# A change to a kernel

A Trainium2 kernel in raw Bass. Each change is traced through the code before it is run; then its result is given, and at the end why.

## The inputs

From the reference program:

~~~python
kernel_name = 'mk_xattn_ffn_d2_seqx_r8_f35d84'
~~~

The reference program's inputs, by name, type and shape:

~~~text
x: float32 [32, 128, 128]
ctx_1024: float32 [32, 77, 128]
L0_xattn_Wq: float32 [128, 128]
L0_xattn_bq: float32 [128]
L0_xattn_Wk: float32 [128, 128]
L0_xattn_bk: float32 [128]
L0_xattn_Wv: float32 [128, 128]
L0_xattn_bv: float32 [128]
L0_xattn_Wo: float32 [128, 128]
L0_xattn_bo: float32 [128]
L0_ffn_Wg: float32 [128, 16]
L0_ffn_w1: float32 [16, 128, 512]
L0_ffn_w2: float32 [16, 512, 128]
L1_ffn_W_up: float32 [512, 128]
L1_ffn_W_down: float32 [128, 512]
L1_ffn_W_q: float32 [512, 128]
L1_ffn_keys: float32 [4, 64, 2, 64]
L1_ffn_down_embed: float32 [512, 128]
L1_ffn_up_embed: float32 [512, 128]
~~~

## The kernel

This version passes the check below. Parts that the changes do not touch are left out, as marked.

~~~python
from contextlib import ExitStack
import numpy as np
import concourse.bass as bass
from concourse import mybir
F32 = mybir.dt.float32
BF16 = mybir.dt.bfloat16
U32 = mybir.dt.uint32
ALU = mybir.AluOpType
ACT = mybir.ActivationFunctionType
AXX = mybir.AxisListType.X
P = 128
D = 128
NT = 32
BT = 4
TT = 2 * BT
NB = NT // BT
NI = NB // 2
TK = 77
HEADS_A = 16
DH = D // HEADS_A
KJ = TK // HEADS_A
KA = KJ * HEADS_A
NE = 16
CAP = NT * P // NE
# ... lines 25 to 27 left out
HP = 4
NK = 64
# ... lines 30 to 37 left out
EPS = 1e-5
MASKED = -1e30
DUMP = NT * P
class Steps:
    def __init__(self, eng, sem):
        self.eng, self.sem, self.n = eng, sem, 0
    def turn(self):
        self.eng.sem_clear(self.sem)
        self.n = 0
    def mark(self, ins):
        ins.then_inc(self.sem, 1)
        self.n += 1
        return self.n
    def need(self, n):
        self.eng.wait_ge(self.sem, n)
    def __call__(self, ins):
        self.need(self.mark(ins))
def program(nc, a):
    with ExitStack() as ctx:
        def sb(name, shape, dt=F32):
            return ctx.enter_context(nc.sbuf_tensor(f"{name}_sb", shape, dt))
        def sem(name):
            return ctx.enter_context(nc.semaphore(name))
        bank = [ctx.enter_context(nc.psum_tensor(f"bank{n}", [P, 512], F32)) for n in range(8)]
        two = range(2)
        x_all = sb("x_all", [P, NT, D])
        ctx_nat = sb("ctx_nat", [TK, NT, D])
        ctx_t = sb("ctx_t", [P, NT, TK])
        ident = sb("ident", [P, P])
        head_mask = sb("head_mask", [P, KA])
        before = sb("before", [P, P], BF16)
        ones_bf = sb("ones_bf", [P, P], BF16)
        causal = sb("causal", [P, TK])
# ... lines 71 to 77 stand in the diff
        vv = [arena[:, p, :].rearrange("p (h w) -> p h w", h=HP) for p in two]
        pp = [arena[:, 2 + p, :].rearrange("p (h w) -> p h w", h=HP) for p in two]
        zeros = arena[:, 2, 0:1024]
        he = [arena[:, 0, p * FC * CAP:(p + 1) * FC * CAP].rearrange("p (c s) -> p c s", c=FC) for p in two]
        xe = [arena[:, 1, b * CAP:(b + 1) * CAP].rearrange("p (s d) -> p s d", s=2) for b in range(NBUF)]
        xe_t = [arena[:, 1, (NBUF + p) * CAP:(NBUF + p + 1) * CAP] for p in two]
        ye = [arena[:, 1, (NBUF + 2 + p) * CAP:(NBUF + 3 + p) * CAP].rearrange("p (s d) -> p s d", s=2) for p in two]
        xh_t = [arena[:, 3, p * BT * P:(p + 1) * BT * P].rearrange("p (b t) -> p b t", b=BT) for p in two]
        wq = sb("wq", [P, D])
        wk_t = sb("wk_t", [P, D])
        wv_t = sb("wv_t", [P, D])
        wo_t = sb("wo_t", [P, D])
# ... lines 90 to 99 stand in the diff
        up_e = sb("up_e", [P, FC, D])
        wq1 = sb("wq1", [P, HP, D])
        keys1 = sb("keys1", [P, HP, NK])
# ... lines 103 to 107 left out
        mv, mv2 = sb("mv", [P, TT, 2]), sb("mv2", [P, TT, 2])
        ve, rstd, nb, ve2, rstd2, nb2 = (sb(n, [P, TT]) for n in "ve rstd nb ve2 rstd2 nb2".split())
        xn = [sb(f"xn{p}", [P, BT, D]) for p in two]
        xn_t = [sb(f"xn_t{p}", [P, BT, P]) for p in two]
# ... lines 112 to 122 stand in the diff
        lexp = sb("lexp", [P, TT, NE])
        lsum = sb("lsum", [P, TT])
        e_less = sb("e_less", [P, TT])
        onehot = sb("onehot", [P, TT, NE], BF16)
        oh_sums = sb("oh_sums", [P, BT, NE], BF16)
        carry = sb("carry", [P, NE], BF16)
        place = sb("place", [P, TT, NE])
        loc = sb("loc", [P, TT])
        valid = sb("valid", [P, TT])
        row_f = sb("row_f", [P, TT])
        scatter_row = [sb(f"scatter_row{n}", [P, TT], U32) for n in two]
        w1 = [sb(f"w1_{b}", [P, F]) for b in range(NBUF)]
        w2 = [sb(f"w2_{b}", [P, FC, D]) for b in range(NBUF)]
        made_row = sb("made_row", [P, NT], U32)
        yg = [sb(f"yg{p}", [P, BT, D]) for p in two]
# ... lines 138 to 141 left out
        cbias, cscale, cve2, cve3, crstd, cnb = ([sb(f"{n}{p}", [P, BT]) for p in two] for n in "cbias cscale cve2 cve3 crstd cnb".split())
        cbn2, cbn3 = ([sb(f"{n}{p}", [P, BT, 6]) for p in two] for n in "cbn2 cbn3".split())
        cmv2, cmv3 = ([sb(f"{n}{p}", [P, BT, 2]) for p in two] for n in "cmv2 cmv3".split())
# ... lines 145 to 150 left out
        made_x = picked_all[:, :, :].rearrange("p o w -> p (o w)")[:, 0:NT * D].rearrange("p (n d) -> p n d", n=NT)
# ... lines 152 to 159 left out
        wts_kv, wts_a, wts_d, wts_z, ctx_in = map(sem, "wts_kv wts_a wts_d wts_z ctx_in".split())
        held = sem("held")
        consts, pool_steps, dve_steps, act_steps = sem("consts"), sem("pool_steps"), sem("dve_steps"), sem("act_steps")
        x_in = [sem(f"x_in{p}") for p in two]
        zeroed = sem("zeroed")
# ... lines 165 to 174 stand in the diff
        xet_mm, xet_ready, h_mm, h_lo, h_hi, y_mm, y_ready = map(sem, "xet_mm xet_ready h_mm h_lo h_hi y_mm y_ready".split())
        y_out = [sem(f"y_out{p}") for p in two]
        made_row_ready = sem("made_row_ready")
        gathered = [sem(f"gathered{n}") for n in range(NB)]
        cc_mm, cc_ready = sem("cc_mm"), sem("cc_ready")
        (x2_ready, cstat2_ready, crstd2_ready, cstat3_ready, crstd3_ready, cxnt_mm, cxnt_ready, csc_mm, cmax_ready, cbias_ready, cexp_ready, cpt_mm,
         cpt_ready, co_mm, x3_ready, croot3_ready) = map(sem, (
            "x2_ready cstat2_ready crstd2_ready cstat3_ready crstd3_ready cxnt_mm cxnt_ready csc_mm cmax_ready cbias_ready cexp_ready cpt_mm "
            "cpt_ready co_mm x3_ready croot3_ready").split())
        (down_mm, xt3_mm, xt3_ready, cxh_ready, sim_mm, sim_ready, score_mm, up_mm, h1_ready, near_ready, vv_ready,
         best_ready, own_ready, bexp_ready, norm_ready, pp_ready, picked_ready, weighed, silu_ready, tail_ready, wt_mm,
         out_mm, x4_ready) = map(sem, (
            "down_mm xt3_mm xt3_ready cxh_ready sim_mm sim_ready score_mm up_mm h1_ready near_ready vv_ready "
            "best_ready own_ready bexp_ready norm_ready pp_ready picked_ready weighed silu_ready tail_ready wt_mm "
            "out_mm x4_ready").split())
        xt_in = [sem(f"xt_in{p}") for p in two]
        wt_ready = [sem(f"wt_ready{p}") for p in two]
# ... lines 192 to 197 left out
        stored = [sem(f"stored{p}") for p in two]
# ... lines 199 to 215 left out
        def _(sp):
# ... lines 217 to 227 left out
            sp.dma_start(keys1[:, :, :], a["keys"]).then_inc(wts_z, 16)
# ... lines 229 to 236 left out
            for n in two:
                for p in two:
                    sp.wait_ge(scattered[n][p], 16 * BT * (NI // 2))
# ... lines 240 to 244 left out
            def experts(i, more):
                for b in range(NBUF):
# ... lines 247 to 252 left out
                    if more:
# ... lines 254 to 256 left out
            with sp.Fori(0, NE // NBUF - 1) as i:
                experts(i, True)
            experts(NE // NBUF - 1, False)
# ... lines 260 to 282 left out
        def _(pool):
            step = Steps(pool, pool_steps)
            step(pool.memset(ident[:, :], 0.0))
            step(pool.affine_select(out=ident[:, :], in_=ident[:, :], compare_op=ALU.not_equal, fill=1.0, base=0,
                                    pattern=[[-1, P]], channel_multiplier=1))
            hm = head_mask[:, :].rearrange("p (j h) -> p j h", j=KJ)
            step(pool.memset(head_mask[:, :], 1.0))
            step(pool.affine_select(out=hm, in_=hm, compare_op=ALU.is_ge, fill=0.0, base=0,
# ... lines 291 to 297 stand in the diff
            pool.nop().then_inc(consts, 1)
            step(pool.memset(before[:, :], 1.0))
            step(pool.affine_select(out=before[:, :], in_=before[:, :], compare_op=ALU.is_ge, fill=0.0, base=-1,
# ... lines 301 to 303 left out
            step(pool.affine_select(out=causal[:, :], in_=causal[:, :], compare_op=ALU.is_ge, fill=MASKED, base=0,
                                    pattern=[[-1, TK]], channel_multiplier=1))
            step(pool.iota(expert_less[:, :], [[1, NE]], -NE, 0, True))
# ... lines 307 to 326 stand in the diff
                pool.wait_ge(oh_ready, i + 1)
                step(pool.tensor_tensor(oh_sums[:, :, :], onehot[:, 0:BT, :], onehot[:, BT:TT, :], ALU.add))
                step(pool.tensor_tensor(oh_sums[:, 0:2, :], oh_sums[:, 0:2, :], oh_sums[:, 2:4, :], ALU.add))
                step(pool.tensor_tensor(oh_sums[:, 0, :], oh_sums[:, 0, :], oh_sums[:, 1, :], ALU.add))
                pool.wait_ge(loc_mm, i + 1)
# ... lines 332 to 341 stand in the diff
                step(pool.tensor_tensor(row_f[:, :], row_f[:, :], dump_row[:, tiles], ALU.add))
                if i >= 2:
                    for p in two:
                        pool.wait_ge(scattered[i % 2][p], 16 * BT * (i // 2))
                pool.tensor_copy(scatter_row[i % 2][:, :], row_f[:, :]).then_inc(rows_ready, 1)
            def scatters(i, p):
                pool.wait_ge(xh_ready, 2 * i + p + 1)
                hold(pool, rows_ready, i + 1)
                for t in range(BT):
# ... lines 351 to 371 stand in the diff
                for n in range(g * BT, g * BT + BT):
                    pool.indirect_dma_start(out=made_x[:, n, :], out_offset=None, in_=a["made"],
                                            in_offset=bass.IndirectOffsetOnAxis(ap=made_row[:, n:n + 1], axis=0)
                                            ).then_inc(gathered[g], 16)
            def biases3(g):
# ... lines 377 to 380 left out
                step(pool.tensor_tensor(cnb[p][:, :], cmv3[p][:, :, 0], crstd[p][:, :], ALU.mult))
                pool.tensor_scalar(cnb[p][:, :], cnb[p][:, :], -1.0, None, ALU.mult).then_inc(crstd3_ready, 1)
            for p in two:
                pool.wait_ge(y_out[p], 16 + 16 * (NE // 2))
# ... lines 385 to 393 left out
            def sums(i, p):
                pool.wait_ge(near_ready, 2 * i + p + 1)
                pool.tensor_tensor(vv[p][:, 0:HP - 1, 0:DENSE].rearrange("p h (i j) -> p h i j", i=XI),
                                   near[p][:, 0:HP - 1, 2 * TOP:3 * TOP].unsqueeze(3).broadcast_to([P, HP - 1, XI, NK]),
                                   sim_y[p][:, :, :].unsqueeze(2).broadcast_to([P, HP - 1, XI, NK]),
                                   ALU.add).then_inc(vv_ready, 1)
            def weigh(i, p):
                pool.wait_ge(pp_ready, 2 * i + p + 1)
                pool.wait_ge(picked_ready, 1 + 2 * i + p + 1)
                pool.tensor_tensor(pp[p][:, :, :], pp[p][:, :, :], picked[p][:, :, :], ALU.mult).then_inc(weighed, 1)
# ... lines 404 to 409 left out
        def _(act):
            begin(act, (*wt_ready, xet_ready, h1_ready))
            for t, name in ((wk_t, "wk_t"), (wv_t, "wv_t")):
                act.dma_start(t[:, :], a[name]).then_inc(wts_kv, 16)
            for t, src in ((bk[:, :], a["bk"].rearrange("(e o) -> e o", o=1)), (bv[:, :], a["bv"].rearrange("(e o) -> e o", o=1))):
# ... lines 415 to 421 stand in the diff
            def normalise(first, dst, scale, bias, done):
                for t in range(BT):
# ... lines 424 to 431 stand in the diff
            def tokens_out(i, p):
                act.wait_ge(xnt_mm, 2 * i + p + 1)
                if i:
                    act.wait_ge(sc_mm, 2 * (i - 1) + p + 1)
                copy(xnt_ready, xn_t[p][:, :, :], bank[2 + p][:, :].rearrange("p (b t) -> p b t", b=BT))
            def keys_out(i, p):
# ... lines 438 to 440 left out
                copy(g_ready, gk[p][:, :, :], bank[p][:, 0:BT * KA].rearrange("p (b k) -> p b k", b=BT))
            def exps(i, p):
                act.wait_ge(shift_ready, 2 * i + p + 1)
                act.activation(attn[p][:, :, :], attn[p][:, :, :], ACT.Exp, scale=DH ** -0.5).then_inc(exp_ready, 1)
            def probabilities_out(i, p):
# ... lines 446 to 452 stand in the diff
                    act.wait_ge(lg_mm, 2 * (i - 1) + p + 1)
                copy(xht_ready, xh_t[p], bank[6][:, :].rearrange("p (b t) -> p b t", b=BT))
            def slot_rows(i, p):
                act.wait_ge(rstd2_ready, i + 1)
                if i >= 2:
                    act.wait_ge(scattered[i % 2][p], 16 * BT * (i // 2))
                normalise(i * TT + p * BT, rows_of[i % 2][p], rstd2[:, p * BT:p * BT + BT], nb2[:, p * BT:p * BT + BT], xh_ready)
            def choice_exps(i):
                act.wait_ge(lshift_ready, i + 1)
                act.activation(lexp[:, :, :], lexp[:, :, :], ACT.Exp).then_inc(lexp_ready, 1)
            def turn(i, j, more):
                exps(i, 0)
                if j is not None:
# ... lines 466 to 471 stand in the diff
                    normalised(i + 1, 0)
                    normalised(i + 1, 1)
                attended_out(i, 1)
                if j is not None:
                    choice_exps(j)
# ... lines 477 to 490 stand in the diff
                turn(i, i - 1 if i else None, i + 1 < NI)
            slot_rows(NI - 1, 1)
            choice_exps(NI - 1)
            for n, (lo, hi) in enumerate(pieces):
                act.wait_ge(cc_mm, n + 1)
                copy(cc_ready, ctx_row[:, lo:hi], bank[(0, 2, 3, 4, 6)[n]][:, 0:hi - lo])
            with act.Fori(0, NE // NBUF) as i:
                def slots_out(b):
                    act.wait_ge(h_mm, 1 + NBUF * i + max(b - 1, 0))
                    act.wait_ge(xet_mm, 1 + NBUF * i + b + 1)
                    copy(xet_ready, xe_t[b % 2][:, :], bank[b % 2][:, 0:CAP])
# ... lines 502 to 511 left out
                        slots_out(b + 2)
            def tokens_out(g):
                act.wait_ge(cxnt_mm, g + 1)
# ... lines 515 to 521 stand in the diff
                step(act.activation(cve2[p][:, :], cmv2[p][:, :, 1], ACT.Ln, bias=eps_d[:, 0:1], scale=float(D)))
                if g >= 2:
                    act.wait_ge(cbias_ready, g - 1)
                act.activation(cscale[p][:, :], cve2[p][:, :], ACT.Exp, scale=-0.5).then_inc(crstd2_ready, 1)
            def roots3(g):
                p = g % 2
                act.wait_ge(cstat3_ready, g + 1)
                step(act.activation(cve3[p][:, :], cmv3[p][:, :, 1], ACT.Ln, bias=eps1[:, 0:1]))
                if g >= 2:
                    act.wait_ge(crstd3_ready, g - 1)
                act.activation(crstd[p][:, :], cve3[p][:, :], ACT.Exp, scale=-0.5).then_inc(croot3_ready, 1)
            def exps(g):
# ... lines 534 to 538 left out
                for t in range(BT):
                    ins = act.activation(sc[p][:, t, :], sc[p][:, t, :], ACT.Exp, bias=cbias[p][:, t:t + 1],
                                         scale=cscale[p][:, t:t + 1], accum_out=csum[p][:, t:t + 1])
                ins.then_inc(cexp_ready, 1)
            def probabilities_out(g):
# ... lines 544 to 546 left out
                copy(cpt_ready, p_t[g % 2][:, :, :], bank[4 * (g % 2) + 2][0:TK, :].rearrange("p (b t) -> p b t", b=BT))
# ... lines 548 to 552 left out
            def last_tokens_out(g):
                act.wait_ge(xt3_mm, g + 1)
                copy(xt3_ready, x3_t[:, g * BT:g * BT + BT, :],
                     bank[4 * (g % 2) + 3][:, :].rearrange("p (b t) -> p b t", b=BT))
            act.preload_act_table_set("natural_log_exp_and_others")
            tokens_out(0)
            roots2(0)
# ... lines 560 to 588 left out
            def best_exps(i):
                for p in two:
                    act.wait_ge(best_ready, 1 + 2 * i + p + 1)
                    act.activation(bexp[p][:, :, :], best[p][:, :, :], ACT.Exp).then_inc(bexp_ready, 1)
            def exps(i, p):
# ... lines 594 to 598 left out
                act.activation(pp[p][:, :, :], vv[p][:, :, :], ACT.Exp).then_inc(pp_ready, 1)
# ... lines 600 to 608 left out
            def turn(i, j, more):
# ... lines 610 to 616 left out
                if more:
# ... lines 618 to 621 left out
                if more:
# ... lines 623 to 639 left out
        def _(pe):
            begin(pe, (xet_mm, h_mm, y_mm, up_mm))
            pe.wait_ge(consts, 1)
            def tile(i, p, t):
                return x_all[:, i * TT + p * BT + t, :]
            def keys_values(i, p):
                blk = slice(i * TT + p * BT, i * TT + p * BT + BT)
# ... lines 647 to 649 left out
                kv = bank[p][:, :].rearrange("p (v b k) -> p v b k", v=2, b=BT)
                pe.matmul(kv[:, 0], wk_t[:, :], ctx_t[:, blk, 0:KA], start=True, stop=True)
                pe.matmul(kv[:, 1], wv_t[:, :], ctx_t[:, blk, 0:KA], start=True, stop=True).then_inc(kv_mm, 1)
# ... lines 653 to 664 stand in the diff
                if i:
                    pe.wait_ge(shift_ready, 2 * (i - 1) + p + 1)
                for t in range(BT):
                    ins = pe.transpose(bank[2 + p][:, t * P:(t + 1) * P], xn[p][:, t, :], ident[:, :])
                ins.then_inc(xnt_mm, 1)
# ... lines 670 to 694 stand in the diff
                if 2 * i + p:
                    pe.wait_ge(xht_ready, 2 * i + p)
                for t in range(BT):
                    ins = pe.transpose(bank[6][:, t * P:(t + 1) * P], tile(i, p, t), ident[:, :])
# ... lines 699 to 705 stand in the diff
                    ins = pe.matmul(bank[7][:, (p * BT + t) * NE:(p * BT + t + 1) * NE], xh_t[p][:, t, :], wg_c[:, :],
                                    start=True, stop=True)
                ins.then_inc(lg_mm, 1)
            def places(i):
                o = bank[7][:, 256:256 + TT * NE]
                pe.wait_ge(oh_ready, i + 1)
                pe.matmul(o, before[:, :], onehot[:, :, :], start=True, stop=False)
                for t in range(TT - 1):
                    left = TT - 1 - t
                    pe.matmul(o[:, (t + 1) * NE:].rearrange("p (b e) -> p b e", b=left), ones_bf[:, :],
                              onehot[:, t:t + 1, :].broadcast_to([P, left, NE]), start=False, stop=False)
                if i:
                    pe.wait_ge(carry_ready, i)
                pe.matmul(o.rearrange("p (b e) -> p b e", b=TT), ones_bf[:, :],
                          carry[:, :].unsqueeze(1).broadcast_to([P, TT, NE]), start=False, stop=True).then_inc(loc_mm, 1)
# ... lines 721 to 723 left out
            pe.wait_ge(consts, 2)
            pe.wait_ge(wts_a, 16 * 5)
            pe.matmul(bank[7][:, 0:NE], centre[:, :], wg[:, :], start=True, stop=True).then_inc(wg_mm, 1)
# ... lines 727 to 730 left out
            def turn(i, j, more):
# ... lines 732 to 739 left out
                if more:
# ... lines 741 to 773 left out
            pe.wait_ge(loc_read, NI)
# ... lines 775 to 807 left out
            pe.wait_ge(y_ready, 1 + NE)
# ... lines 809 to 868 left out
            def keys(i):
# ... lines 870 to 902 left out
            def turn(i, j, more):
# ... lines 904 to 906 left out
                if more:
                    keys(i + 1)
# ... lines 909 to 911 left out
                for p in two:
                    down(i, p)
                    if more:
# ... lines 915 to 917 left out
            keys(FIRST)
# ... lines 919 to 928 left out
            for p in two:
                back(NT // 2 - 1, p, more=False)
# ... lines 931 to 933 left out
        def _(dve):
            begin(dve, (y_ready, x4_ready, best_ready, picked_ready))
            step = Steps(dve, dve_steps)
            def own_tile(i, p, t):
                return x_all[:, i * TT + p * BT + t, :]
            def own_statistics(i, p, bn, mv, done):
# ... lines 940 to 942 left out
                for t in range(BT):
                    ins = dve.bn_aggr(mv[:, p * BT + t, :], bn[:, p * BT + t, :])
# ... lines 945 to 951 stand in the diff
                dve.wait_ge(kv_mm, 2 * i + p + 1)
                if i:
# ... lines 954 to 956 left out
                for v, (dst, bias, done) in enumerate(((km, bk, km_ready), (vm, bv, vm_ready))):
                    dve.scalar_tensor_tensor(out=dst[p][:, :, :], in0=kv[:, v], scalar=bias[:, 0:1],
                                             in1=head_mask[:, :].unsqueeze(1).broadcast_to([P, BT, KA]),
                                             op0=ALU.add, op1=ALU.mult).then_inc(done, 1)
            def values(i, p):
# ... lines 962 to 970 stand in the diff
                if i:
                    dve.wait_ge(at_mm, 2 * (i - 1) + p + 1)
                s = bank[2 + p][:, 0:BT * KA].rearrange("p (b j h) -> p b j h", b=BT, j=KJ)
                m = smax[p][:, :].rearrange("p (b h) -> p b h", b=BT)
                step(dve.tensor_reduce(m, s.rearrange("p b j h -> p b h j"), AXX, ALU.max))
                dve.tensor_tensor(attn[p][:, :, :].rearrange("p b (j h) -> p b j h", j=KJ), s,
                                  m.unsqueeze(2).broadcast_to([P, BT, KJ, HEADS_A]), ALU.subtract).then_inc(shift_ready, 1)
            def divide(i, p):
                dve.wait_ge(exp_ready, 2 * i + p + 1)
                s = attn[p][:, :, :].rearrange("p b (j h) -> p b j h", j=KJ)
                m = ssum[p][:, :].rearrange("p (b h) -> p b h", b=BT)
                step(dve.tensor_reduce(m, s.rearrange("p b j h -> p b h j"), AXX, ALU.add))
                step(dve.reciprocal(ssum[p][:, :], ssum[p][:, :]))
                dve.tensor_tensor(s, s, m.unsqueeze(2).broadcast_to([P, BT, KJ, HEADS_A]), ALU.mult).then_inc(attn_ready, 1)
            def add_attention(i, p):
                blk = x_all[:, i * TT + p * BT:i * TT + p * BT + BT, :]
                dve.wait_ge(o_mm, 2 * i + p + 1)
                dve.tensor_tensor(blk, blk, bank[4 + p][:, :].rearrange("p (b d) -> p b d", b=BT), ALU.add).then_inc(x1_ready, 1)
            def statistics2(i, p):
                if i:
                    dve.wait_ge(rstd2_ready, i)
                hold(dve, x1_ready, 2 * i + p + 1)
                own_statistics(i, p, bn2, mv2, stat2_ready)
            def choices(i):
                lg = bank[7][:, 0:TT * NE].rearrange("p (b e) -> p b e", b=TT)
                numbers = expert_less[:, :].unsqueeze(1).broadcast_to([P, TT, NE])
                dve.wait_ge(lg_mm, 2 * i + 2)
                if i:
                    dve.wait_ge(carry_ready, i)
                    dve.wait_ge(rows_ready, i)
                step(dve.tensor_reduce(lmax[:, :], lg, AXX, ALU.max))
                step(dve.tensor_tensor(logit[:, :, :], lg, lmax[:, :].unsqueeze(2).broadcast_to([P, TT, NE]), ALU.subtract))
                step(dve.scalar_tensor_tensor(out=place[:, :, :], in0=logit[:, :, :], scalar=0.0, in1=numbers,
                                              op0=ALU.is_ge, op1=ALU.mult))
                step(dve.tensor_reduce(e_less[:, :], place[:, :, :], AXX, ALU.min))
# ... lines 1006 to 1012 stand in the diff
                                  ALU.mult).then_inc(lshift_ready, 1)
            def locations(i):
                dve.wait_ge(loc_mm, i + 1)
                dve.wait_ge(oh_ready, i + 1)
                if i:
                    dve.wait_ge(rows_ready, i)
                dve.tensor_tensor(place[:, :, :], onehot[:, :, :],
                                  bank[7][:, 256:256 + TT * NE].rearrange("p (b e) -> p b e", b=TT),
                                  ALU.mult).then_inc(loc_read, 1)
                dve.wait_ge(loc_read, i + 1)
                dve.tensor_reduce(loc[:, :], place[:, :, :], AXX, ALU.add).then_inc(loc_ready, 1)
            def gates(i):
                dve.wait_ge(lexp_ready, i + 1)
                step(dve.tensor_reduce(lsum[:, :], lexp[:, :, :], AXX, ALU.add))
                step(dve.reciprocal(lsum[:, :], lsum[:, :]))
                dve.wait_ge(rows_ready, i + 1)
                step(dve.tensor_tensor(gate[:, i * TT:i * TT + TT], lsum[:, :], valid[:, :], ALU.mult))
            def turn(i, j, more):
# ... lines 1031 to 1036 left out
                if more:
                    statistics1(i + 1, 0)
# ... lines 1039 to 1042 left out
                if more:
                    keys_values(i + 1, 0)
                add_attention(i, 1)
                if more:
                    keys_values(i + 1, 1)
                statistics2(i, 1)
                if i + 2 < NI:
                    statistics1(i + 2, 1)
# ... lines 1051 to 1065 stand in the diff
            statistics1(1, 1)
# ... lines 1067 to 1072 stand in the diff
                made = bank[1 + 4 * r][:, 0:HP * NK].rearrange("p (c k) -> p c k", c=HP)
                dve.tensor_copy(put[:, 0:2, 0:NK - XI], made[:, 0:2, XI:NK])
                dve.tensor_copy(put[:, 0:2, NK - XI:NK], made[:, 0:2, 0:XI])
                dve.tensor_copy(put[:, 2:4], made[:, 2:4]).then_inc(z_ready, 1)
            gates(NI - 1)
            with dve.Fori(0, NE // NBUF) as i:
# ... lines 1079 to 1083 left out
                def rows_out(b):
                    dve.wait_ge(y_mm, 1 + NBUF * i + b + 1)
                    dve.wait_ge(y_out[b % 2], 16 + 32 * i + 16 * (b // 2))
                    dve.tensor_copy(ye[b % 2][:, :, :], bank[6 + b % 2][:, 0:CAP].rearrange("p (s d) -> p s d", s=2)
# ... lines 1088 to 1097 left out
            def combine(g):
                dve.wait_ge(gathered[g], 16 * BT)
                for n in range(g * BT, g * BT + BT):
                    ins = dve.scalar_tensor_tensor(out=tile(n), in0=made_x[:, n, :], scalar=gate[:, n:n + 1],
                                                   in1=tile(n), op0=ALU.mult, op1=ALU.add)
                ins.then_inc(x2_ready, 1)
            def statistics(g, bn, mv, done):
# ... lines 1105 to 1108 left out
                for t in range(BT):
                    ins = dve.bn_aggr(mv[p][:, t, :], bn[p][:, t, :])
                ins.then_inc(done, 1)
# ... lines 1112 to 1121 left out
            def maximum(g):
# ... lines 1123 to 1128 left out
                dve.tensor_reduce(cmax[p][:, :], sc[p][:, :, :], AXX, ALU.max, negate=True).then_inc(cmax_ready, 1)
            def biases(g):
# ... lines 1131 to 1133 left out
                dve.tensor_tensor(cbias[p][:, :], cmax[p][:, :], cscale[p][:, :], ALU.mult).then_inc(cbias_ready, 1)
# ... lines 1135 to 1182 left out
            def own_sums(i, p):
                dve.wait_ge(near_ready, 2 * i + p + 1)
                dve.tensor_tensor(vv[p][:, HP - 1, 0:DENSE].rearrange("p (i j) -> p i j", i=XI),
                                  near[p][:, HP - 1, 2 * TOP:3 * TOP].unsqueeze(2).broadcast_to([P, XI, NK]),
                                  sims(p)[:, 1, HP - 1, :].unsqueeze(1).broadcast_to([P, XI, NK]),
                                  ALU.add).then_inc(own_ready, 1)
# ... lines 1189 to 1220 left out
            def result(j, p):
                dve.wait_ge(out_mm, 2 * j + p + 1)
                xs = x_all[:, bass.ds(2 * j + p, 1), :].rearrange("p o d -> p (o d)")
                dve.tensor_tensor(xs, xs, bank[4 * p + 3][:, 0:D], ALU.add).then_inc(x4_ready, 1)
# ... lines 1225 to 1258 left out
def kernel(**inputs):
# ... lines 1260 to 1262 left out
    keys = i["L1_ffn_keys"].transpose(2, 0, 3, 1)
    keys = keys.reshape(2, HP // 2, 2 * NK, NK).reshape(HP, P, NK).transpose(1, 0, 2)
# ... lines 1265 to 1280 left out
~~~

## The check

Each version is built for the chip and then run in the instruction-level simulator with its race detector on. The run must end, and the outputs must be finite and agree with the reference within bounds. A version can fail by a data race, a semaphore race, a deadlock, NaN or inf, wrong values, a read of memory that it has not written, or a refusal by the build. The simulator fills memory that was never written with NaN and refuses most reads of bytes that still belong to an earlier tile.

## Change 1, to the kernel above

~~~diff
--- before.py
+++ after.py
@@ -71,7 +71,6 @@
         expert_less = sb("expert_less", [P, NE])
         centre = sb("centre", [P, P])
         dump_row = sb("dump_row", [P, NT])
-        minus_half = sb("minus_half", [P, TT])
         eps1 = sb("eps1", [P, 1])
         eps_d = sb("eps_d", [P, 1])
         arena = sb("arena", [P, 4, HP * WIDE])
@@ -90,10 +89,11 @@
         bq = sb("bq", [P, 1])
         bk = sb("bk", [P, 1])
         bv = sb("bv", [P, 1])
-        bo_rows = sb("bo_rows", [KA, D])
+        bo_rows = sb("bo_rows", [P, D])
         wg = sb("wg", [P, NE])
         wg_c = sb("wg_c", [P, NE])
-        bq_rows = sb("bq_rows", [P, P])
+        wq_c = sb("wq_c", [P, D])
+        wq_sum = sb("wq_sum", [P, 1])
         w_up_t = sb("w_up_t", [P, F])
         w_down_t = sb("w_down_t", [P, FC, D])
         down_t = sb("down_t", [P, PE_N])
@@ -112,11 +112,11 @@
         km = [sb(f"km{p}", [P, BT, KA]) for p in two]
         vm = [sb(f"vm{p}", [P, BT, KA]) for p in two]
         gk = [sb(f"gk{p}", [P, BT, KA]) for p in two]
-        uv = [sb(f"uv{p}", [KA, BT, D]) for p in two]
+        uv = [sb(f"uv{p}", [P, BT // 2, D]) for p in two]
         smax = [sb(f"smax{p}", [P, BT * HEADS_A]) for p in two]
         ssum = [sb(f"ssum{p}", [P, BT * HEADS_A]) for p in two]
         attn = [sb(f"attn{p}", [P, BT, KA]) for p in two]
-        attn_t = [sb(f"attn_t{p}", [KA, BT, P]) for p in two]
+        attn_t = [sb(f"attn_t{p}", [P, BT // 2, P]) for p in two]
         xh = [sb(f"xh{p}", [P, BT, D]) for p in two]
         logit = sb("logit", [P, TT, NE])
         lmax = sb("lmax", [P, TT])
@@ -165,10 +165,10 @@
         z_mm, z_ready = sem("z_mm"), sem("z_ready")
         (stat1_ready, rstd1_ready, stat2_ready, rstd2_ready, xn_ready, xnt_mm, xnt_ready, kv_mm, km_ready, vm_ready, g_mm, g_ready, u_mm, u_ready,
          sc_mm, shift_ready, exp_ready, attn_ready, at_mm, at_ready, o_mm, x1_ready, xh_ready, xht_mm, xht_ready,
-         lg_mm, lshift_ready, lexp_ready, oh_ready, carry_ready, loc_mm, loc_read, loc_ready, rows_ready, wg_mm, wg_ready) = map(sem, (
+         lg_mm, lshift_ready, lexp_ready, oh_ready, carry_ready, loc_mm, loc_read, loc_ready, rows_ready, wg_mm, wg_ready, wq_ready, root1_ready, root2_ready) = map(sem, (
             "stat1_ready rstd1_ready stat2_ready rstd2_ready xn_ready xnt_mm xnt_ready kv_mm km_ready vm_ready g_mm g_ready u_mm u_ready "
             "sc_mm shift_ready exp_ready attn_ready at_mm at_ready o_mm x1_ready xh_ready xht_mm xht_ready "
-            "lg_mm lshift_ready lexp_ready oh_ready carry_ready loc_mm loc_read loc_ready rows_ready wg_mm wg_ready").split())
+            "lg_mm lshift_ready lexp_ready oh_ready carry_ready loc_mm loc_read loc_ready rows_ready wg_mm wg_ready wq_ready root1_ready root2_ready").split())
         scattered = [[sem(f"scattered{n}{p}") for p in two] for n in two]
         w_in = [sem(f"w_in{b}") for b in range(NBUF)]
         xe_in = [sem(f"xe_in{b}") for b in range(NBUF)]
@@ -291,7 +291,6 @@
                                     pattern=[[0, KJ], [-DH, HEADS_A]], channel_multiplier=1))
             step(pool.affine_select(out=hm, in_=hm, compare_op=ALU.is_ge, fill=0.0, base=DH - 1,
                                     pattern=[[0, KJ], [DH, HEADS_A]], channel_multiplier=-1))
-            step(pool.memset(minus_half[:, :], -0.5))
             step(pool.memset(eps1[:, :], EPS))
             step(pool.memset(eps_d[:, :], EPS * D))
             step(pool.tensor_scalar(centre[:, :], ident[:, :], -1.0 / D, None, ALU.add))
@@ -307,20 +306,21 @@
             step(pool.iota(dump_row[:, :], [[P, NT]], DUMP, 1, True))
             step(pool.memset(carry[:, :], 0.0))
             pool.nop().then_inc(consts, 1)
-            def roots1(i):
-                pool.wait_ge(stat1_ready, 2 * i + 2)
+            def biases1(i):
+                pool.wait_ge(root1_ready, i + 2)
                 if i:
                     pool.wait_ge(xn_ready, 2 * i)
-                step(pool.tensor_scalar(ve[:, :], mv[:, :, 1], EPS, None, ALU.add))
-                step(pool.tensor_tensor(rstd[:, :], ve[:, :], minus_half[:, :], ALU.pow))
                 step(pool.tensor_tensor(nb[:, :], mv[:, :, 0], rstd[:, :], ALU.mult))
-                pool.tensor_scalar(nb[:, :], nb[:, :], -1.0, None, ALU.mult).then_inc(rstd1_ready, 1)
-            def roots2(i):
-                pool.wait_ge(stat2_ready, 2 * i + 2)
+                pool.tensor_scalar(nb[:, :], nb[:, :], -1.0, 1.0, ALU.mult, ALU.add).then_inc(rstd1_ready, 1)
+            def first_biases1(p):
+                tiles = slice(p * BT, p * BT + BT)
+                pool.wait_ge(root1_ready, p + 1)
+                step(pool.tensor_tensor(nb[:, tiles], mv[:, tiles, 0], rstd[:, tiles], ALU.mult))
+                pool.tensor_scalar(nb[:, tiles], nb[:, tiles], -1.0, 1.0, ALU.mult, ALU.add).then_inc(rstd1_ready, 1)
+            def biases2(i):
+                pool.wait_ge(root2_ready, i + 1)
                 if i:
                     pool.wait_ge(xh_ready, 2 * i)
-                step(pool.tensor_scalar(ve2[:, :], mv2[:, :, 1], EPS, None, ALU.add))
-                step(pool.tensor_tensor(rstd2[:, :], ve2[:, :], minus_half[:, :], ALU.pow))
                 step(pool.tensor_tensor(nb2[:, :], mv2[:, :, 0], rstd2[:, :], ALU.mult))
                 pool.tensor_scalar(nb2[:, :], nb2[:, :], -1.0, None, ALU.mult).then_inc(rstd2_ready, 1)
             def counts(i):
@@ -332,10 +332,11 @@
                 pool.tensor_tensor(carry[:, :], carry[:, :], oh_sums[:, 0, :], ALU.add).then_inc(carry_ready, 1)
             def rows(i):
                 tiles = slice(i * TT, i * TT + TT)
+                pool.wait_ge(oh_ready, i + 1)
+                step(pool.tensor_scalar(row_f[:, :], e_less[:, :], float(CAP), float(NE * CAP), ALU.mult, ALU.add))
                 pool.wait_ge(loc_ready, i + 1)
                 pool.tensor_scalar(valid[:, :], loc[:, :], float(CAP), None, ALU.is_lt)
                 step(pool.tensor_scalar(loc[:, :], loc[:, :], float(CAP - 1), None, ALU.min))
-                step(pool.tensor_scalar(row_f[:, :], e_less[:, :], float(CAP), float(NE * CAP), ALU.mult, ALU.add))
                 step(pool.tensor_tensor(gather_row[:, tiles], row_f[:, :], loc[:, :], ALU.add))
                 step(pool.tensor_tensor(row_f[:, :], gather_row[:, tiles], dump_row[:, tiles], ALU.subtract))
                 step(pool.tensor_tensor(row_f[:, :], row_f[:, :], valid[:, :], ALU.mult))
@@ -351,21 +352,23 @@
                     pool.indirect_dma_start(out=a["slots"], out_offset=bass.IndirectOffsetOnAxis(
                         ap=scatter_row[i % 2][:, p * BT + t:p * BT + t + 1], axis=0), in_=rows_of[i % 2][p][:, t, :], in_offset=None
                     ).then_inc(scattered[i % 2][p], 16)
-            roots1(0)
+            first_biases1(0)
             step(pool.memset(zeros, 0.0))
+            first_biases1(1)
             for n in range(4):
                 pool.dma_start(a["slots"][n * 1024:(n + 1) * 1024, :].rearrange("(p r) d -> p (r d)", p=P),
                                zeros).then_inc(zeroed, 16)
-            roots1(1)
+            biases1(1)
             for i in range(NI):
-                roots2(i)
-                counts(i)
+                biases2(i)
+                if i + 1 < NI:
+                    counts(i)
                 rows(i)
                 if i == 0:
                     pool.wait_ge(zeroed, 64)
                 scatters(i, 0)
                 if i + 2 < NI:
-                    roots1(i + 2)
+                    biases1(i + 2)
                 scatters(i, 1)
             pool.tensor_copy(made_row[:, :], gather_row[:, :]).then_inc(made_row_ready, 1)
             def gathers(g):
@@ -415,7 +418,7 @@
                 act.dma_start(t, src).then_inc(wts_kv, 16)
             for t, src in ((wq[:, :], a["wq"]), (wo_t[:, :], a["wo_t"]), (bq[:, :], a["bq"].rearrange("(e o) -> e o", o=1)),
                            (wg[:, :], a["wg"]),
-                           (bo_rows[:, :], a["bo"].rearrange("(o e) -> o e", o=1).broadcast_to([KA, D]))):
+                           (bo_rows[:, :], a["bo"].rearrange("(o e) -> o e", o=1).broadcast_to([P, D]))):
                 act.dma_start(t, src).then_inc(wts_a, 16)
             def copy(done, dst, src):
                 act.activation(dst, src, ACT.Copy).then_inc(done, 1)
@@ -424,8 +427,27 @@
                     ins = act.activation(dst[:, t, :], x_all[:, first + t, :], ACT.Identity,
                                          bias=bias[:, t:t + 1], scale=scale[:, t:t + 1])
                 ins.then_inc(done, 1)
+            step = Steps(act, act_steps)
+            def root(dst, var, bias):
+                step(act.activation(dst, var, ACT.Ln, bias=bias[:, 0:1]))
+                return act.activation(dst, dst, ACT.Exp, scale=-0.5)
+            def roots1(i):
+                act.wait_ge(stat1_ready, 2 * i + 2)
+                if i > 1:
+                    act.wait_ge(rstd1_ready, i + 1)
+                root(rstd[:, :], mv[:, :, 1], eps1).then_inc(root1_ready, 1)
+            def first_roots1(p):
+                act.wait_ge(stat1_ready, p + 1)
+                tiles = slice(p * BT, p * BT + BT)
+                root(rstd[:, tiles], mv[:, tiles, 1], eps1).then_inc(root1_ready, 1)
+            def roots2(i):
+                act.wait_ge(stat2_ready, 2 * i + 2)
+                if i:
+                    act.wait_ge(rstd2_ready, i)
+                    act.wait_ge(lshift_ready, i)
+                root(rstd2[:, :], mv2[:, :, 1], eps1).then_inc(root2_ready, 1)
             def normalised(i, p):
-                act.wait_ge(rstd1_ready, i + 1)
+                act.wait_ge(rstd1_ready, i + 2 if i else p + 1)
                 if i:
                     act.wait_ge(xnt_mm, 2 * (i - 1) + p + 1)
                 normalise(i * TT + p * BT, xn[p], rstd[:, p * BT:p * BT + BT], nb[:, p * BT:p * BT + BT], xn_ready)
@@ -446,7 +468,7 @@
                 act.wait_ge(at_mm, 2 * i + p + 1)
                 if i:
                     act.wait_ge(o_mm, 2 * (i - 1) + p + 1)
-                copy(at_ready, attn_t[p][:, :, :], bank[4 + p][0:KA, :].rearrange("p (b t) -> p b t", b=BT))
+                copy(at_ready, attn_t[p][:, :, :], bank[4 + p][:, 0:BT // 2 * P].rearrange("p (b t) -> p b t", b=BT // 2))
             def attended_out(i, p):
                 act.wait_ge(xht_mm, 2 * i + p + 1)
                 if i:
@@ -466,6 +488,8 @@
                     slot_rows(j, 1)
                 probabilities_out(i, 0)
                 exps(i, 1)
+                if more:
+                    roots1(i + 1)
                 probabilities_out(i, 1)
                 attended_out(i, 0)
                 if more:
@@ -477,14 +501,20 @@
                 if more:
                     keys_out(i + 1, 0)
                     tokens_out(i + 1, 0)
+                roots2(i)
+                if more:
                     keys_out(i + 1, 1)
                 slot_rows(i, 0)
                 if more:
                     tokens_out(i + 1, 1)
+            act.preload_act_table_set("natural_log_exp_and_others")
+            act.wait_ge(consts, 1)
+            first_roots1(0)
             normalised(0, 0)
-            normalised(0, 1)
+            first_roots1(1)
             keys_out(0, 0)
             tokens_out(0, 0)
+            normalised(0, 1)
             keys_out(0, 1)
             tokens_out(0, 1)
             for i in range(NI):
@@ -515,7 +545,6 @@
                 if g >= 2:
                     act.wait_ge(csc_mm, g - 1)
                 copy(cxnt_ready, xn_t[g % 2][:, :, :], bank[4 * (g % 2)][:, :].rearrange("p (b t) -> p b t", b=BT))
-            step = Steps(act, act_steps)
             def roots2(g):
                 p = g % 2
                 act.wait_ge(cstat2_ready, g + 1)
@@ -653,12 +682,14 @@
             def projected_keys(i, p):
                 pe.wait_ge(km_ready, 2 * i + p + 1)
                 pe.wait_ge(vm_ready, 2 * i + p + 1)
-                pe.matmul(bank[p][:, 0:BT * KA], wq[:, :], km[p][:, :, :].rearrange("p b k -> p (b k)"),
+                pe.wait_ge(wq_ready, 1)
+                pe.matmul(bank[p][:, 0:BT * KA], wq_c[:, :], km[p][:, :, :].rearrange("p b k -> p (b k)"),
                           start=True, stop=True).then_inc(g_mm, 1)
             def values(i, p):
                 pe.wait_ge(g_ready, 2 * i + p + 1)
-                for t in range(BT):
-                    ins = pe.matmul(bank[p][0:KA, t * D:(t + 1) * D], vm[p][:, t, :], wo_t[:, :], start=True, stop=True)
+                for u in range(BT // 2):
+                    ins = pe.matmul(bank[p][:, u * D:(u + 1) * D], vm[p][:, 2 * u:2 * u + 2, :].rearrange("p b k -> p (b k)"),
+                                    wo_t[:, :], start=True, stop=True)
                 ins.then_inc(u_mm, 1)
             def tokens_t(i, p):
                 pe.wait_ge(xn_ready, 2 * i + p + 1)
@@ -670,25 +701,25 @@
             def scores(i, p):
                 pe.wait_ge(xnt_ready, 2 * i + p + 1)
                 pe.wait_ge(g_ready, 2 * i + p + 1)
-                pe.wait_ge(wg_ready, 1)
-                pe.matmul(bank[2 + p][:, 0:BT * KA], bq_rows[:, :], km[p][:, :, :].rearrange("p b k -> p (b k)"),
-                          start=True, stop=False)
                 for t in range(BT):
                     ins = pe.matmul(bank[2 + p][:, t * KA:(t + 1) * KA], xn_t[p][:, t, :], gk[p][:, t, :],
-                                    start=False, stop=t == BT - 1)
+                                    start=True, stop=True)
                 ins.then_inc(sc_mm, 1)
             def probabilities_t(i, p):
                 pe.wait_ge(attn_ready, 2 * i + p + 1)
                 if i:
                     pe.wait_ge(x1_ready, 2 * (i - 1) + p + 1)
-                for t in range(BT):
-                    ins = pe.transpose(bank[4 + p][0:KA, t * P:(t + 1) * P], attn[p][:, t, :], ident[:, :])
+                for u in range(BT // 2):
+                    ins = pe.transpose(bank[4 + p][:, u * P:(u + 1) * P],
+                                       attn[p][:, 2 * u:2 * u + 2, :].rearrange("p b k -> p (b k)"), ident[:, :])
                 ins.then_inc(at_mm, 1)
             def attention(i, p):
                 pe.wait_ge(at_ready, 2 * i + p + 1)
                 pe.wait_ge(u_ready, 2 * i + p + 1)
                 for t in range(BT):
-                    ins = pe.matmul(bank[4 + p][:, t * D:(t + 1) * D], attn_t[p][:, t, :], uv[p][:, t, :], start=True, stop=True)
+                    keys = slice(t % 2 * KA, t % 2 * KA + KA)
+                    ins = pe.matmul(bank[4 + p][:, t * D:(t + 1) * D], attn_t[p][keys, t // 2, :], uv[p][keys, t // 2, :],
+                                    start=True, stop=True)
                 ins.then_inc(o_mm, 1)
             def attended_t(i, p):
                 pe.wait_ge(x1_ready, 2 * i + p + 1)
@@ -699,7 +730,7 @@
                 ins.then_inc(xht_mm, 1)
             def logits(i, p):
                 pe.wait_ge(xht_ready, 2 * i + p + 1)
-                pe.wait_ge(wg_ready, 2)
+                pe.wait_ge(wg_ready, 1)
                 if i:
                     pe.wait_ge(loc_read, i)
                 for t in range(BT):
@@ -945,7 +976,7 @@
                 ins.then_inc(done, 1)
             def statistics1(i, p):
                 if i:
-                    dve.wait_ge(rstd1_ready, i)
+                    dve.wait_ge(rstd1_ready, i + 1)
                 hold(dve, x_in[p], 16 + 32 * i + 32)
                 own_statistics(i, p, bn, mv, stat1_ready)
             def keys_values(i, p):
@@ -962,9 +993,9 @@
                 dve.wait_ge(u_mm, 2 * i + p + 1)
                 if i:
                     dve.wait_ge(o_mm, 2 * (i - 1) + p + 1)
-                dve.scalar_tensor_tensor(out=uv[p][:, :, :], in0=bo_rows[:, :].unsqueeze(1).broadcast_to([KA, BT, D]),
+                dve.scalar_tensor_tensor(out=uv[p][:, :, :], in0=bo_rows[:, :].unsqueeze(1).broadcast_to([P, BT // 2, D]),
                                          scalar=1.0 / HEADS_A,
-                                         in1=bank[p][0:KA, :].rearrange("p (b d) -> p b d", b=BT),
+                                         in1=bank[p][:, 0:BT // 2 * D].rearrange("p (b d) -> p b d", b=BT // 2),
                                          op0=ALU.mult, op1=ALU.add).then_inc(u_ready, 1)
             def shift(i, p):
                 dve.wait_ge(sc_mm, 2 * i + p + 1)
@@ -1006,7 +1037,7 @@
                 dve.tensor_tensor(onehot[:, :, :], numbers, e_less[:, :].unsqueeze(2).broadcast_to([P, TT, NE]),
                                   ALU.is_equal).then_inc(oh_ready, 1)
             def choice_shift(i):
-                dve.wait_ge(rstd2_ready, i + 1)
+                dve.wait_ge(root2_ready, i + 1)
                 if i:
                     dve.wait_ge(lexp_ready, i)
                 dve.tensor_tensor(lexp[:, :, :], logit[:, :, :], rstd2[:, :].unsqueeze(2).broadcast_to([P, TT, NE]),
@@ -1051,15 +1082,20 @@
                 if j is not None:
                     gates(j)
                 choices(i)
-                choice_shift(i)
+                if more:
+                    choice_shift(i)
             step.turn()
             statistics1(0, 0)
-            statistics1(0, 1)
             dve.wait_ge(consts, 2)
             dve.wait_ge(wts_kv, 64)
             dve.wait_ge(wts_a, 16 * 5)
-            dve.tensor_copy(bq_rows[:, :], bq[:, :].broadcast_to([P, P])).then_inc(wg_ready, 1)
+            step(dve.tensor_reduce(wq_sum[:, :], wq[:, :], AXX, ALU.add))
+            step(dve.scalar_tensor_tensor(out=wq_sum[:, :], in0=wq_sum[:, :], scalar=-1.0, in1=bq[:, :],
+                                          op0=ALU.mult, op1=ALU.add))
+            step(dve.tensor_scalar(wq_sum[:, :], wq_sum[:, :], 1.0 / D, None, ALU.mult))
+            dve.tensor_scalar(wq_c[:, :], wq[:, :], wq_sum[:, 0:1], None, ALU.add).then_inc(wq_ready, 1)
             keys_values(0, 0)
+            statistics1(0, 1)
             keys_values(0, 1)
             dve.wait_ge(wg_mm, 1)
             dve.tensor_copy(wg_c[:, :], bank[7][:, 0:NE]).then_inc(wg_ready, 1)
@@ -1067,6 +1103,7 @@
             for i in range(NI):
                 turn(i, i - 1 if i else None, i + 1 < NI)
             locations(NI - 1)
+            choice_shift(NI - 1)
             dve.wait_ge(z_mm, 2 * HP)
             for r in two:
                 put = z1[:, :].rearrange("p (c r k) -> p c r k", c=HP, r=2)[:, :, r]
~~~

### Trace

1. The diff, in order.
 - Buffers: `minus_half` goes. `bo_rows` becomes [128, 128]. `bq_rows` gives way to `wq_c` [128, 128] and `wq_sum` [128, 1]. `uv` and `attn_t` go from [64, 4, 128] to [128, 2, 128].
 - Semaphores: `wq_ready`, `root1_ready` and `root2_ready` are new.
 - Pool: the `pow` roots become `biases1`, `first_biases1` and `biases2`. `nb` gains +1. `counts` is skipped for the last i, and the `row_f` start moves up in `rows`.
 - ACT: `root`, `roots1`, `first_roots1` and `roots2` are new, `Steps` is built earlier, the table preload is added and the start order changes.
 - PE: `wq_c` feeds banks 0/1, values and transposes are packed in pairs, scores lose the bias matmul, and attention reads partition halves into banks 4/5.
 - DVE: thresholds shift, `wq_c` is computed, `statistics1(0, 1)` comes later, and `choice_shift(NI - 1)` moves after `locations`.

2. Sizes. KJ = 4, so KA = 64; BT = 4, TT = 8, NI = 4. `uv` and `attn_t` fall from 2048 to 1024 bytes per partition each, four buffers in all. `wq_c` merely takes the place of `bq_rows`. Space shrinks.

3. Does the bias algebra hold? `nb = 1 - mean*rstd`, so `xn` is xhat + 1. `wq_sum` ends as (bq - sum_d wq)/D, and `wq_c` is wq plus that. The product over d is wq·xhat + sum wq + c·sum(xhat) + D·c. With sum(xhat) = 0 it equals wq·xhat + bq. `wq` has e on partitions, as the lhsT use against `km` shows, so reducing along X is over d. `biases2` keeps no +1, as the slot rows need. Values are right.

4. Who writes `wq_c` and its inputs? DVE waits for `wts_a` at 80, and three `step(...)` calls separate the dependent writes of `wq_sum`. The last write increments `wq_ready`, and PE has `pe.wait_ge(wq_ready, 1)`. `wg_ready` is now incremented once, and `logits` waits for 1. Closed.

5. `root1_ready` and `rstd1_ready` counts. `first_roots1(0)`, `first_roots1(1)`, `roots1(1)`, `(2)`, `(3)` give root1 = 1, 2, 3, 4, 5. Pool waits for 1 and 2, then `i + 2` = 3, 4, 5, and brings rstd1 to the same values. `normalised(0, p)` waits for p + 1; `normalised(1)` for 3; `normalised(3)` for 5. All match.

6. Is `rstd` or `mv` overwritten too soon? `roots1(1)` has no explicit rstd1 wait, but `normalised(0, 1)` earlier on ACT waited for 2, so both first Pool reads are complete. `roots1(2)` waits for 3, the end of `biases1(1)`. ACT's own older scale reads are known complete: `tokens_out` has waited for `xnt_mm`, which PE increments after its wait for `xn_ready`. `statistics1(1, p)` waits for 2 and `statistics1(2, 1)` for 3, so every reader of `mv` is past. The first halves use disjoint columns. `nb` is guarded by `xn_ready` at 2*i. Closed.

7. `eps1` and the Exp read of the Ln result. `eps1` is stepped before the first `consts` increment, and ACT waits for consts 1. `step` separates Ln and Exp. Both functions are in the preloaded set, which the Trainium skill says holds exp and ln. The later Python function named `roots2` is defined after all phase-one turns have run. `Steps` keeps its count, so later waits remain above the nine earlier marks.

8. `rstd2`. `roots2(i)` waits for rstd2_ready i, which ends Pool's read, and lshift_ready i, which ends DVE's read in `choice_shift(i - 1)`. ACT's `slot_rows(i - 1, 1)` came earlier in turn i. `choice_shift(i)` now waits for root2_ready i + 1, and `slot_rows` still waits for Pool's `rstd2_ready`. Closed by these waits and, for ACT's own `slot_rows(i - 1, 1)`, by the at_mm wait of `probabilities_out(i, 1)`, which follows the exp_ready of the later `exps(i, 1)`.

9. Can the new ACT work form a cycle? `roots1(i + 1)` waits for stat1 = 2i + 4. For i = 0 the four marks are (0,0), (0,1), (1,1), (1,0); the last is in DVE turn 0 ahead of `add_attention(0, 1)`, so it need not await `probabilities_out(0, 1)`. In a middle turn, i = 1, mark 5 comes from turn 0 and mark 6 from turn 1. `biases1(2)` is in Pool iteration 0 after `scatters(0, 0)`, which needs `slot_rows(0, 0)` from ACT turn 0. `roots2(i)` is before `slot_rows(i, 0)`, and DVE's `choices(i)` needs `attended_out(i, 1)` from ACT, which is earlier. No cycle shows. PE's start order is left out, so nothing is concluded about `tokens_t(0, 1)` beyond that.

10. Last trip. Without `counts(3)`, carry_ready stops at 3; printed waits ask for i, at most 3. `rows(3)` waits for `oh_ready` 4 itself. `choice_shift(3)` after `locations(3)` reads `logit` and `rstd2`, neither of which `locations` writes. ACT's `choice_exps(3)` waits for lshift 4, and `gates(3)` follows. Closed.

11. Packed values. For u = 0 the stationary is `vm[p][:, 0:2, :]`, 128 keys, written to `bank[p]` columns 0..127; u = 1 writes 128..255. `g_ready` shows that `gk` was evacuated. Rows 0..63 are tile 2u and rows 64..127 tile 2u + 1. DVE reads exactly 256 columns against a `bo_rows` of 128 rows. The transpose gives the same row layout in `bank[4 + p]`, and ACT copies 256 columns. `attn_t[keys, t // 2]` picks the matching half. Indices agree.

12. Scores. Four `start=True, stop=True` groups fill disjoint columns of bank 2 + p. Each is complete in itself, so cleared written-bits do no harm.

13. Attention matmuls on the array. For t = 0 `keys` is 0..63, for t = 1 it is 64..127, then 0..63 and 64..127 again. Outputs go to `bank[4 + p]` columns 0..127, 128..255, 256..383, 384..511, all 128 partitions. Before the change all four read partitions 0..63, one row tile. Now consecutive matmuls use different row groups. What orders t = 0 against t = 1? The loop has no wait; only the last carries `then_inc(o_mm, 1)`. The page "TensorE: Matmul & The Clock Gate" in the Trainium skill says that matmuls at different row groups run concurrently, with starts about 4 ns apart. Program-order completion does not separate their writes.

14. Do disjoint columns save it? The Trainium skill's "PSUM — Partial Sum Buffer" states that different row tiles cannot access one PSUM bank at the same time and that software must keep them apart. Two TensorE writes from different row tiles into one bank and quadrant raised the collision error at four or more fp32 columns. Here each writes 128 columns in the same bank and all four quadrants. Different addresses do not help, so this is an unordered PSUM bank conflict, first met in `attention(0, 0)` between t = 0 and t = 1.

15. Weighing. The handshakes, algebra and packing close. The one fault is the alternating row tiles in `attention`, present in each of its eight calls. Whether the race detector models row-tile concurrency is the remaining doubt; if it holds all PE instructions in queue order, nothing else found would fail. The forecast is a data race by PSUM bank conflict.

Verdict before the run: it fails with a data race (chance of passing: 42 in 100).

### Result

The version failed with a data race.

~~~text
PsumBankConflict: PSUM bank conflict (core 0): PE WRITE(bank4) and the earlier PE WRITE(bank4) both use PSUM bank 4, partitions 0-31, and nothing orders them: the earlier instruction is PE instruction #30 and engine PE is only synchronized with PE instructions through #27. PSUM collision: two Tensor Engine matmuls from different row tiles (stationary operands at SBUF partitions 0 and 64, tiling mode 64x128) write the same PSUM bank quadrant (partitions 0-127 and 0-127) without ordering. The PE array runs different row tiles of one tiling mode concurrently; on trn2 this is NRT error 1004 (PSUM_COLLISION) at 4 or more fp32 columns per matmul and silently wrong sums at 1-2 columns.
Prior Instruction I-1612 :  PE Matmult wait:S[u_ready]>=1 out=[dt.float32@bank4_set:[[512, 128], [1, 128]]] in=[dt.float32@uv0_sb_set:[[256, 64], [1, 128]], dt.float32@attn_t0_sb_set:[[256, 64], [1, 128]]] start_tensor_calc=True stop_tensor_calc=True tile_size=(64, 128) tile_position=(0, 0) 
Current Instruction I-1613 :  PE Matmult out=[dt.float32@bank4_set+128:[[512, 128], [1, 128]]] in=[dt.float32@uv0_sb_set+16384:[[256, 64], [1, 128]], dt.float32@attn_t0_sb_set+16384:[[256, 64], [1, 128]]] start_tensor_calc=True stop_tensor_calc=True tile_size=(64, 128) tile_position=(64, 0) 
~~~

## Trying a fix

Steps 13 and 14 found it: I-1612 and I-1613 are t = 0 and t = 1 of `attention(0, 0)`, at tile positions (0, 0) and (64, 0), both writing bank4. A repair must make PE wait for the even matmuls' completion before the odd ones; no spare bank is provable from printed lines.

~~~diff
--- before.py
+++ after.py
@@ -171,4 +171,5 @@
             "lg_mm lshift_ready lexp_ready oh_ready carry_ready loc_mm loc_read loc_ready rows_ready wg_mm wg_ready wq_ready root1_ready root2_ready").split())
         scattered = [[sem(f"scattered{n}{p}") for p in two] for n in two]
+        o_half = sem("o_half")
         w_in = [sem(f"w_in{b}") for b in range(NBUF)]
         xe_in = [sem(f"xe_in{b}") for b in range(NBUF)]
@@ -717,9 +718,13 @@
                 pe.wait_ge(at_ready, 2 * i + p + 1)
                 pe.wait_ge(u_ready, 2 * i + p + 1)
-                for t in range(BT):
-                    keys = slice(t % 2 * KA, t % 2 * KA + KA)
-                    ins = pe.matmul(bank[4 + p][:, t * D:(t + 1) * D], attn_t[p][keys, t // 2, :], uv[p][keys, t // 2, :],
-                                    start=True, stop=True)
-                ins.then_inc(o_mm, 1)
+                for h in two:
+                    if h:
+                        pe.wait_ge(o_half, 2 * i + p + 1)
+                    rows = slice(h * KA, h * KA + KA)
+                    for u in range(BT // 2):
+                        t = 2 * u + h
+                        ins = pe.matmul(bank[4 + p][:, t * D:(t + 1) * D], attn_t[p][rows, u, :], uv[p][rows, u, :],
+                                        start=True, stop=True)
+                    ins.then_inc(o_mm if h else o_half, 1)
             def attended_t(i, p):
                 pe.wait_ge(x1_ready, 2 * i + p + 1)
~~~

Tiles 0 and 2 share one row tile and finish before the wait on `o_half` lets tiles 1 and 3 start, so no two row tiles meet in bank 4 or 5. `o_mm` keeps one increment per call, and `o_half` reaches 2 * i + p + 1 if calls run in that order, which is likely. The wait is for earlier PE work, so it adds no cycle. Left are one more semaphore and a second fault in PE's unprinted turn order. Chance of passing: 83 in 100.

The patched version passed the check.

The pass confirms that the wait on `o_half` orders the conflicting writes; the patched version was not run on a chip. It cures the fault and adds no more order than that: every even tile conflicts with every odd one. Given up is the overlap of differing row tiles within a call. The forecast's "likely" on call order rests on left-out lines; the pass agrees with it. The "must" of the try is too strong: the odd tiles could go first, with the wait before the even ones, and keeping all four tiles on partitions 0..63, as before the change, would also avoid the conflict.

## Why change 1 failed

The rule is the one that step 14 cites from the PSUM page: matmuls from different row tiles of one tiling mode may not write one bank and quadrant unordered, and software has to keep them apart. Before the change all four matmuls used `attn_t[p][:, t, :]` on partitions 0..63, a single row tile, for which queue order was enough. A chip would be harmed too: the same page measured PSUM_COLLISION at four or more fp32 columns, and each matmul here writes 128.

The trace in hindsight. The forecast was right, by the right cause. Steps 13 and 14 decided it. The result settles the doubt in step 15: the checker does model row tiles running concurrently. The patched version changes only this ordering and passes, so in the simulator the handshakes closed in steps 4 to 10 hold as well, and the PE start order that step 9 left open brought no fault there.

To carry over. When a change packs operands into partition halves, check which row tile each matmul then uses: matmuls from different row tiles of one tiling mode into one PSUM bank and quadrant need a wait or an explicit drain between them, even on disjoint columns.
